# A change to a kernel

A Trainium2 kernel in raw Bass. Each change is traced through the code before it is run; then its result is given, and at the end why.

## The inputs

From the reference program:

~~~python
kernel_name = 'mk_seq_preln_d2_jaxref_r8_3e2ecb'
~~~

The reference program's inputs, by name, type and shape:

~~~text
L0_attn_inputs: float32 [4, 512, 128]
L0_attn_A: float32 [128]
L0_attn_BC: float32 [128, 128]
L0_ffn_wqkv: float32 [2, 128, 1536]
L0_ffn_q_scale: float32 [2, 64]
L0_ffn_k_scale: float32 [2, 64]
L0_ffn_wo: float32 [2, 512, 128]
L0_ffn_ln_g: float32 [2, 128]
L0_ffn_ln_b: float32 [2, 128]
L0_ffn_w1: float32 [2, 128, 682]
L0_ffn_b1: float32 [2, 682]
L0_ffn_w2: float32 [2, 341, 128]
L0_ffn_b2: float32 [2, 128]
L1_attn_Wq: float32 [128, 128]
L1_attn_bq: float32 [128]
L1_attn_Wk: float32 [128, 128]
L1_attn_bk: float32 [128]
L1_attn_Wv: float32 [128, 1024]
L1_attn_bv: float32 [1024]
L1_attn_gamma: float32 [128]
L1_attn_beta: float32 [128]
L1_ffn_gate_w: float32 [128, 32]
L1_ffn_shared_gate_w: float32 [128, 256]
L1_ffn_shared_up_w: float32 [128, 256]
L1_ffn_shared_down_w: float32 [256, 128]
L1_ffn_routed_gate_w: float32 [32, 128, 256]
L1_ffn_routed_up_w: float32 [32, 128, 256]
L1_ffn_routed_down_w: float32 [32, 256, 128]
~~~

## The kernel

This version passes the check below. Parts that the changes do not touch are left out, as marked.

~~~python
import concourse.bass as bass
from concourse import mybir
from contextlib import ExitStack
FP = mybir.dt.float32
BF = mybir.dt.bfloat16
I32 = mybir.dt.int32
U32 = mybir.dt.uint32
ALU = mybir.AluOpType
ACT = mybir.ActivationFunctionType
AX = mybir.AxisListType
P = 128
BATCH, SEQ = 4, 512
TOK = BATCH * SEQ
NT = SEQ // P
TILES = TOK // P
PAIRS = BATCH // 2
EPS = 1e-5
BANK = 512
LAYERS, HEADS, DH, WIN = 2, 8, 64, 64
# ... lines 20 to 24 left out
VW = DH + 1
H1, DK = 8, 16
GRP = 8
VG = P // GRP
PARTS = 6
RUNS = ((0, 0, 0, 3), (3, 0, 1, 2), (5, 0, 2, 1))
LEAD = 22
KS = PARTS * DK
NSH = 3
EXP, INTER = 32, 256
# ... lines 35 to 42 left out
def after(it, per_pair, n):
    return it * per_pair + max(n, 0) + 1
# ... lines 45 to 52 left out
def build(nc, A, out):
    with ExitStack() as ctx:
# ... lines 55 to 61 left out
        region_r = sb("region_r", [P, 2 * 4096])
        used = {}
        def part(region, width, dt=FP):
            at = used.get(region.name, 0)
# ... lines 66 to 89 left out
        xr = sb("xr", [P, TILES, P])
# ... lines 91 to 108 left out
        mv = sb("mv", [P, NT, 2])
        rstd = sb("rstd", [P, NT])
        ssum = sb("ssum", [P, 2 * HEADS])
        ssum_c = sb("ssum_c", [P, 2 * HEADS])
        var_eps = sb("var_eps", [P, NT])
        eps = sb("eps", [P, NT])
        neg_half = sb("neg_half", [P, 2 * HEADS])
        rnorm = sb("rnorm", [P, 2 * HEADS])
        length = part(region_a, 2 * HEADS)
        root = part(region_a, 2 * HEADS)
        newton = part(region_a, 2 * HEADS)
# ... lines 120 to 122 left out
        def stack(region, at):
            return region[:, at:at + H1 * SEQ // 2].bitcast(BF).rearrange("p (h t) -> p h t", h=H1)
        half_st = H1 * SEQ // 2
        qst = [stack(region_b, 0), stack(region_b, half_st), stack(region_r, 0)]
        kst = [stack(region_b, 2 * half_st), stack(region_b, 3 * half_st), stack(region_r, half_st)]
        pt = [region_r[:, 4096 + i * 2048:4096 + (i + 1) * 2048].rearrange("p (h t) -> p h t", h=4) for i in range(2)]
# ... lines 129 to 135 stand in the diff
              rot_b[:, :].rearrange("p (t h g) -> p t h g", t=NT, h=H1),
              region_a[:, V1_AT:V1_AT + 1024].rearrange("p (t h g) -> p t h g", t=NT, h=H1)]
        at_sb = [oT[i][:, :, :].rearrange("p c t -> p (c t)") for i in range(2)]
        att = y[1]
        ones_f = sb("ones_f", [P, EXP])
        sel = sb("sel", [P, 2, 2 * (VG + 1)])
        gate_w = hT[1][:, 384:384 + EXP]
        gb1 = sb("gb1", [P, 2])
        bqk = sb("bqk", [P, 2])
        mneg = [sb(f"mneg{i}", [P, H1 * NT]) for i in range(2)]
        shift_r = hT[1][0:H1 * NT, 0:P]
        shift_p = hT[1][0:H1 * NT, P:P + NSH * P // 2].bitcast(BF).rearrange("p (r t) -> p r t", r=NSH)
# ... lines 148 to 151 left out
        wgu = region_a[:, :].rearrange("p (e n) -> p e n", e=EXP)
        wd = region_d[:, 0:EXP * IC * P].rearrange("p (e c n) -> p e c n", e=EXP, c=IC)
        h_m = region_b[:, half_st:2 * half_st].rearrange("p (t c) -> p t c", t=TILES)
        hT_m = region_b[:, 3 * half_st:4 * half_st]
        lg_sb = y[0][:, :, :].rearrange("p t c -> p (t c)")
        sg, su = region_r[:, 0:256], region_r[:, 256:512]
        sd = region_r[:, 512:768].rearrange("p (c n) -> p c n", c=IC)
        consts, tri_f = region_r[:, 768:896], region_r[:, 896:1024]
        tri = region_r[:, 1024:1088].bitcast(BF)
        ones_b = region_r[:, 1088:1152].bitcast(BF)
        hot = region_r[:, 1152:1408].bitcast(BF).rearrange("p (t e) -> p t e", t=TILES)
        silu_s = [region_b[:, 4096 + i * 512:4608 + i * 512] for i in range(2)]
        act_s = [region_b[:, at:at + 1024].rearrange("p (c t) -> p c t", c=IC) for at in (5120, 9344)]
        y_g = region_b[:, 0:2048].rearrange("p (t c) -> p t c", t=TILES)
        m1, m2 = region_r[:, 2048:2560], region_r[:, 2560:3072]
        m3 = region_r[0:1, 3072:3072 + (LOOP_TILES + AHEAD) * EXP]
        xs_in_sb = [region_r[:, 5120 + i * P:5120 + (i + 1) * P] for i in range(AHEAD)]
        xsT = [region_r[:, 5632 + i * P:5632 + (i + 1) * P] for i in range(2)]
        silu_r = [region_r[:, 5888 + i * INTER:5888 + (i + 1) * INTER] for i in range(2)]
        act_r = [region_r[:, 6400 + i * INTER:6400 + (i + 1) * INTER] for i in range(2)]
        actT = [region_r[:, 6912 + i * INTER:6912 + (i + 1) * INTER] for i in range(2)]
        ys = [region_r[:, 7424 + i * P:7424 + (i + 1) * P] for i in range(AHEAD)]
        rmax, rev2, esc, score, slot_f = (region_b[:, 8608 + i * TILES:8608 + (i + 1) * TILES] for i in range(5))
        slot_i = region_b[:, 8688:8704].bitcast(U32)
        ntile, incl, base_e = (region_b[:, 8704 + i * EXP:8704 + (i + 1) * EXP] for i in range(3))
# ... lines 177 to 180 left out
        base_c = region_r[:, 0:NT * 2 * DH].rearrange("p (t z d) -> p t z d", t=NT, z=2)
        base_s = region_r[:, 512:1024].rearrange("p (t z d) -> p t z d", t=NT, z=2)
        scales = region_r[:, 1024:1024 + LAYERS * 4 * DH].rearrange("p (l c z d) -> p l c z d", l=LAYERS, c=2, z=2)
        mask_f = region_r[:, 2048:2048 + 2 * P].rearrange("p (m k) -> p m k", m=2)
        ps = ctx.enter_context(nc.psum_tensor("ps", [P, 8 * BANK], FP))
        def bank(n, width=BANK, of=1):
            return ps[:, n * BANK:n * BANK + width * of]
        S = {n: sem(n) for n in (
            "x_in", "small_in", "w_in", "tabs", "idn", "zero_p", "masks",
            "ln_turn", "norm_turn", "v_turn", "ln_stats", "ln_mv", "ln_eps", "ln_rstd", "ln_out",
            "xnT_mm", "scanned", "bc_mm", "x1", "y_in", "yT_mm", "hT_lo", "hT_hi",
            "qk_mm", "v_mm", "squared", "ssq", "ssq_c", "length", "root", "newton", "rnormed", "normed", "rot_a", "rot_bb", "rotated",
            "v_sb", "qkT_mm", "qkT_sb", "s_mm", "smax", "diffed", "pT_mm", "exped", "o_mm",
            "o_rec", "o_norm", "oT_mm", "oT_sb", "wo_mm", "y_att", "hs_top", "based_y", "based", "hnT_mm", "hnT_sb",
            "up_mm", "gelued", "acted", "down_mm", "y_out", "stored")}
# ... lines 196 to 202 stand in the diff
        M = {n: sem("moe_" + n) for n in (
            "zeros", "zeroed", "w_gu", "w_d", "w_in", "w_gate", "lg_sb", "tri", "hT_mm", "hT_sb", "logits", "step", "rmax", "esc", "hot",
            "rank_mm", "slots", "scaled", "up_mm", "silu", "acted", "down_mm", "x4s", "scattered",
            "sp_turn", "xT_mm", "xT_sb", "gu_mm", "r_silu", "r_act", "actT_mm", "actT_sb", "y_mm", "y_sb", "x4")}
        xs_in = [sem(f"moe_xs_in{i}") for i in range(AHEAD)]
        gathered = [sem(f"moe_gathered{i}") for i in range(BATCH)]
        ys_out = [sem(f"moe_ys_out{i}") for i in range(AHEAD)]
        block = ctx.enter_context(nc.Block())
        def experts(engine, step):
            with engine.Fori(0, PASSES - 1) as i:
                for r in range(AHEAD):
                    step(i, r, False)
            for r in range(AHEAD):
# ... lines 216 to 226 stand in the diff
                    yield "shift", 0, 0
                if m in early:
                    yield *early[m], 0
            for g in range(n):
                yield "probs", g // 16, g % 16
                m = g + LEAD
                if m < n:
                    yield "max", m // 16, m % 16
                if m % 16 == 0 and 16 < m <= n:
# ... lines 236 to 251 stand in the diff
            return 2 * l + s
        def ut(l, s, t):
            return 4 * unit(l, s) + t
# ... lines 255 to 258 left out
        NLN = 8
        def z_pad(v):
            return v[:, :, :, :].rearrange("p t h g -> p (t h g)")
        def xr_tiles(it, s):
            return xr[:, bass.ds(it * (2 * NT) + s * NT, NT), :]
        @block.sync
        def _(sp):
            sp.dma_start(xr[:, :, :], A["x"].rearrange("(t p) c -> p t c", p=P)).then_inc(S["x_in"], 16)
            loads = [(a_col[:, :], A["a"]), (bc_w[:, :], A["bc"]), (base_c, A["tab_c"]), (base_s, A["tab_s"]),
                     (mask_f, A["mask"]), (ln_gb[:, :, :], A["ln_gb"]), (b1[:, :, :, :], A["b1"])]
            for dst, src in loads:
                sp.dma_start(dst, src).then_inc(S["small_in"], 16)
            sp.dma_start(scales, A["scales"].partition_broadcast(P)).then_inc(S["small_in"], 16)
            sp.dma_start(b2[:, :, :], A["b2"].partition_broadcast(P)).then_inc(S["small_in"], 16)
            for l in range(LAYERS):
                sp.dma_start(wqkv[l], A["wqkv"][l, :, :]).then_inc(S["w_in"], 16)
# ... lines 275 to 284 stand in the diff
                         zeros.unsqueeze(1).to_broadcast([P, n_z, ZEROS])).then_inc(M["zeroed"], 16)
            with sp.Fori(0, PAIRS) as it:
                for l in range(LAYERS):
                    for s in range(2):
                        sp.wait_ge(S["v_sb"], after(it, NUT, ut(l, s, 3) + 1))
# ... lines 290 to 293 left out
                    for s in range(2):
                        sp.wait_ge(S["y_att"], after(it, NU, unit(l, s) + 1))
                        h = P // 2
# ... lines 297 to 302 stand in the diff
            chunks = gu_chunks[:14] + [("down", 8 * c) for c in range(4)] + gu_chunks[14:]
            for what, b, i in l1_steps():
                k, g = b % 3, 16 * b + i
                if what == "probs" and g % 3 == 1 and chunks:
                    kind, e0 = chunks.pop(0)
                    sp.wait_ge(T["ex"], g)
                    if (kind, e0) == ("gu", 28):
                        sp.wait_ge(T["pv"], 8 * (BATCH - 1))
                        sp.wait_ge(T["v_sb"], BATCH)
                    if kind == "gu":
                        sp.dma_start(wgu[:, e0:e0 + 2, :], A["wgu"][:, e0:e0 + 2, :]).then_inc(M["w_gu"], 16)
                    else:
                        sp.dma_start(wd[:, e0:e0 + 8, :, :], A["wd"][:, e0:e0 + 8, :, :]).then_inc(M["w_d"], 16)
                if what == "probs" and g == 52:
                    sp.wait_ge(T["f_mm"], 48)
# ... lines 318 to 323 stand in the diff
                    for z in range(2):
                        sp.wait_ge(T["parts"], 2 * b + z + 1)
                        sp.dma_start(parts_dram[z, :, :, :].rearrange("r p t -> p r t"), qk_parts[z]).then_inc(T["stored"], 16)
                if what == "load":
                    sp.wait_ge(T["stored"], 32 * (b + 1))
                    if b >= 3:
                        sp.wait_ge(T["f_mm"], 16 * (b - 2))
                    for row, at_q, at_k, n in RUNS:
                        for z, (st, at) in enumerate(((qst, at_q), (kst, at_k))):
                            sp.dma_start(st[k][row * DK:(row + n) * DK, :, :],
                                         parts_dram[z, at:at + n, :, :].rearrange("r (d h) t -> (r d) h t", h=H1))\
                              .then_inc(st_in[k], 16)
                if what == "shift":
                    sp.wait_ge(T["ms_sb"], b + 1)
                    for j in range(NSH):
                        sp.dma_start(qst[k][KS + j:KS + j + 1, :, :].rearrange("p h (q t) -> p (h q) t", q=NT),
# ... lines 340 to 359 left out
            for b in range(BATCH):
                sp.wait_ge(M["x4"], b + 1)
                rows = out[b * SEQ:(b + 1) * SEQ, :].rearrange("(t p) c -> p t c", p=P)
                sp.dma_start(rows, xr[:, b * NT:(b + 1) * NT, :]).then_inc(S["stored"], 16)
            for r in range(AHEAD):
                sp.wait_ge(xs_in[r], 16 * (PASSES + (r < XT)))
            sp.wait_ge(S["stored"], 16 * BATCH)
        @block.gpsimd
        def _(pool):
# ... lines 369 to 377 left out
            g.memset(neg_half[:, :], -0.5).then_inc(S["idn"], 1)
# ... lines 379 to 383 left out
            with pool.Fori(0, PAIRS) as it:
                def power(n):
                    pool.wait_ge(S["ln_mv"], after(it, NLN, n + 1))
                    g.tensor_tensor(var_eps[:, 0:NT], mv[:, :, 1], eps[:, 0:NT], ALU.add).then_inc(S["ln_eps"], 1)
                    pool.wait_ge(S["ln_eps"], after(it, NLN, n + 1))
                    g.tensor_tensor(rstd[:, :], var_eps[:, 0:NT], neg_half[:, 0:NT], ALU.pow)\
                     .then_inc(S["ln_rstd"], 1)
# ... lines 391 to 393 left out
                for l in range(LAYERS):
# ... lines 395 to 399 left out
                    def refine(u):
                        n = UT * l + u
                        pool.wait_ge(S["root"], after(it, NUT, n + 1))
                        g.tensor_tensor(newton, root, root, ALU.mult).then_inc(S["newton"], 1)
                        pool.wait_ge(S["newton"], after(it, 3 * NUT, 3 * n + 1))
                        g.tensor_tensor(newton, newton, ssum_c[:, :], ALU.mult).then_inc(S["newton"], 1)
                        pool.wait_ge(S["newton"], after(it, 3 * NUT, 3 * n + 2))
                        pool.sem_inc(S["norm_turn"], 1)
                        g.tensor_scalar(newton, newton, -0.5, 1.5, ALU.mult, ALU.add).then_inc(S["newton"], 1)
                        pool.wait_ge(S["newton"], after(it, 3 * NUT, 3 * n + 3))
                        g.tensor_tensor(rnorm[:, :], newton, root, ALU.mult).then_inc(S["rnormed"], 1)
                    def rotate_half(u, half):
                        t, n = u % NT, UT * l + u
                        src = qn[n % 2].rearrange("p (z h j d) -> p z h j d", z=2, h=HEADS, j=2)[:, :, :, 1 - half, :]
                        dst = rotb[n % 2].rearrange("p (z h j d) -> p z h j d", z=2, h=HEADS, j=2)[:, :, :, half, :]
                        tab = tab_s[:, l, t, :, half * 32:half * 32 + 32].unsqueeze(2).to_broadcast([P, 2, HEADS, 32])
                        g.tensor_tensor(dst, src, tab, ALU.mult).then_inc(S["rot_bb"], 1)
# ... lines 417 to 429 left out
                    for s in range(2):
# ... lines 431 to 434 left out
                        last = g.tensor_tensor(ybase[:, :, :], y[s][:, :, :], bb, ALU.add)
                        if l == LAYERS - 1:
                            last.then_inc(S["based_y"], 1)
                            pool.wait_ge(S["based_y"], after(it, 2, s + 1))
# ... lines 439 to 463 stand in the diff
                        g.tensor_tensor(qk_f[z], qk_f[z], part_of(z, 0), ALU.subtract).then_inc(T["rest"], 1)
# ... lines 465 to 472 stand in the diff
            for t in range(TILES):
                g.indirect_dma_start(out=xs_dram[:, :], out_offset=bass.IndirectOffsetOnAxis(ap=slot_i[:, t:t + 1], axis=0),
                                     in_=h_m[:, t, :], in_offset=None).then_inc(M["scattered"], 16)
# ... lines 476 to 482 left out
        def _(a):
# ... lines 484 to 487 left out
            with a.Fori(0, PAIRS) as it:
                for l in range(LAYERS):
                    def lower_half(s):
                        a.wait_ge(S["yT_mm"], after(it, NU, unit(l, s) + 1))
                        act_(hT[s][0:64, :], ps[0:64, 5 * BANK:6 * BANK], ACT.Copy).then_inc(S["hT_lo"], 1)
# ... lines 493 to 502 left out
                    for u in range(UT):
                        s, t, n = u // NT, u % NT, UT * l + u
                        a.wait_ge(S["qk_mm"], after(it, NUT, n + 1))
                        a.wait_ge(S["ssq"], after(it, NUT, n))
                        act_(sq, bank((n % 2) * 2, of=2), ACT.Square).then_inc(S["squared"], 1)
                        a.wait_ge(S["v_mm"], after(it, NUT, n + 1))
                        act_(v_al[s][:, t, :, 0:DH], bank(4).rearrange("p (h d) -> p h d", h=HEADS),
                             ACT.Copy).then_inc(S["v_sb"], 1)
# ... lines 511 to 533 left out
                    for m in range(2 * HC):
                        n = HC * unit(l, 0) + m
                        a.wait_ge(S["up_mm"], after(it, HC * NU, n + 1))
                        a.wait_ge(S["acted"], after(it, HC * NU, n))
                        act_(gel[:, :], ps[0:HW, ((5, 1)[m % 2]) * BANK:((5, 1)[m % 2] + 1) * BANK], ACT.Gelu,
# ... lines 539 to 546 stand in the diff
                    if b:
                        a.wait_ge(T["v_mm"], b)
                    act_(xn1[:, :], bank(l1_bank[what, b, i]), ACT.Identity, scale=gb1[:, 0:1], bias=gb1[:, 1:2])\
                        .then_inc(T["xn_sb"], 1)
                if what == "qk":
                    a.wait_ge(T["qk_mm"], b + 1)
                    if b:
                        a.wait_ge(T["parts"], 2 * b)
                        a.wait_ge(T["stored"], 32 * b)
                    for z, scale in enumerate((DK ** -0.5, 1.0)):
                        src = bank(l1_bank[what, b, i] + z)
                        act_(qk_f[z], src, ACT.Identity, scale=scale, bias=bqk[:, z:z + 1])
                        last = act_(part_of(z, 0), src, ACT.Identity, scale=scale, bias=bqk[:, z:z + 1])
                        last.then_inc(T["part"], 1)
                if what == "split":
                    for z in range(2):
                        a.wait_ge(T["rest"], 2 * b + z + 1)
                        act_(part_of(z, 1), qk_f[z], ACT.Copy).then_inc(T["part"], 1)
                if what == "probs":
# ... lines 566 to 568 left out
                    dst = pt[(i // 2) % 2][:, (i % 2) * 2:(i % 2) * 2 + 2, :].rearrange("p h t -> p (h t)")
                    act_(dst, bank(l1_bank[what, b, i], of=2), ACT.Exp).then_inc(T["ex"], 1)
                if (what, i) == ("probs", 10) or what == "end":
                    hg = int(what == "end")
                    a.wait_ge(T["pv"], 8 * b + 4 * (hg + 1))
# ... lines 574 to 580 stand in the diff
            act_(esc, rmax, ACT.Exp, scale=-1.0).then_inc(M["esc"], 1)
            for n in range(BATCH * IC):
                a.wait_ge(M["up_mm"], n + 1)
                if n >= 2:
# ... lines 585 to 609 left out
            back_sb(0, 0)
            experts(a, act_step)
        @block.vector
        def _(v):
# ... lines 614 to 620 stand in the diff
                last.then_inc(S["ln_stats"], 1)
                v.wait_ge(S["ln_stats"], after(it, NLN, n + 1))
                v.sem_inc(S["ln_turn"], 1)
# ... lines 624 to 635 stand in the diff
            v.wait_ge(S["small_in"], 9 * 16)
            for m in range(2):
                d.tensor_copy(mask_b[:, m, :], mask_f[:, m, :])
            for l in range(LAYERS):
                for z in range(2):
                    d.tensor_tensor(tab_c[:, l, :, z, :], base_c[:, :, z, :],
# ... lines 642 to 652 stand in the diff
            v.wait_ge(S["x_in"], 16)
            with v.Fori(0, PAIRS) as it:
                for s in range(2):
                    norm(it, ln_front(0, s), xr_tiles(it, s), y[s])
                for s in range(2):
                    v.wait_ge(S["xnT_mm"], after(it, 2, s + 1))
                    d.tensor_tensor_scan(hT_scan[s], a_col[:, 0:1].to_broadcast([P, SEQ]), bank(6 + s), 0.0,
                                         ALU.mult, ALU.add).then_inc(S["scanned"], 1)
                for s in range(2):
                    v.wait_ge(S["bc_mm"], after(it, 2, s + 1))
                    d.tensor_tensor(xr_tiles(it, s), xr_tiles(it, s), bank(2 + s).rearrange("p (t c) -> p t c", t=NT),
                                    ALU.add).then_inc(S["x1"], 1)
                    v.wait_ge(S["x1"], after(it, 2, s + 1))
                    norm(it, ln_front(1, s), xr_tiles(it, s), y[s])
                for l in range(LAYERS):
                    def upper_half(s):
                        v.wait_ge(S["yT_mm"], after(it, NU, unit(l, s) + 1))
                        d.tensor_copy(hT[s][64:P, 1:SEQ], ps[64:P, 5 * BANK:6 * BANK - 1]).then_inc(S["hT_hi"], 1)
                    def squares_sum(u):
                        v.wait_ge(S["squared"], after(it, NUT, UT * l + u + 1))
                        d.tensor_reduce(ssum[:, :], sq.rearrange("p (h d) -> p h d", d=DH), AX.X, ALU.add)\
                         .then_inc(S["ssq"], 1)
                    def normalise(u):
                        t, n = u % NT, UT * l + u
                        qk = bank((n % 2) * 2, of=2)
# ... lines 678 to 680 left out
                        d.tensor_tensor(qn[n % 2].rearrange("p (h d) -> p h d", d=DH), qk.rearrange("p (h d) -> p h d", d=DH),
# ... lines 682 to 696 left out
                    def rotate(u):
# ... lines 698 to 700 left out
                        d.tensor_tensor(rot[u % HEADS_LAG], rot[u % HEADS_LAG], rotb[n % 2], ALU.add).then_inc(S["rotated"], 1)
                    def scores_out(u):
# ... lines 703 to 705 left out
                        d.tensor_reduce(smx[n % 2][:, :], sc, AX.X, ALU.max).then_inc(S["smax"], 1)
# ... lines 707 to 720 left out
                    def y_att(s):
                        v.wait_ge(S["wo_mm"], after(it, NU, unit(l, s) + 1))
                        d.tensor_tensor(y[s][:, :, :], y[s][:, :, :], bank(2 + s).rearrange("p (t c) -> p t c", t=NT),
                                        ALU.add).then_inc(S["y_att"], 1)
# ... lines 725 to 731 left out
                    def gated_l0(m):
# ... lines 733 to 735 left out
                        d.scalar_tensor_tensor(out=act[m // HC][:, m % HC, :], in0=ps[0:HW, b0 * BANK:(b0 + 1) * BANK],
                                               scalar=b1[:, l, 0, m % HC:m % HC + 1], in1=gel[:, :], op0=ALU.add,
                                               op1=ALU.mult).then_inc(S["acted"], 1)
                    def y_out(s):
                        v.wait_ge(S["down_mm"], after(it, NU, unit(l, s) + 1))
                        v.wait_ge(S["based"], after(it, NU, unit(l, s) + 1))
                        dst = y[s][:, :, :] if l < LAYERS - 1 else xr_tiles(it, s)
                        d.tensor_tensor(dst, ybase[:, :, :], bank(2 + s).rearrange("p (t c) -> p t c", t=NT),
                                        ALU.add).then_inc(S["y_out"], 1)
# ... lines 745 to 773 left out
                    norm_hs(1)
                    for m in range(1, 2 * HC):
                        gated_l0(m)
# ... lines 777 to 790 stand in the diff
                    if b >= 3:
                        v.wait_ge(T["pv"], 8 * (b - 2))
                    d.tensor_tensor(v1[b % 3][:, :, :, 0:VG], bank(l1_bank[what, b, i]).rearrange("p (t h g) -> p t h g", t=NT, h=H1),
                                    bvg.rearrange("p (h g) -> p h g", h=H1).unsqueeze(1).to_broadcast([P, NT, H1, VG]),
                                    ALU.add).then_inc(T["v_sb"], 1)
                if what == "max":
# ... lines 797 to 799 left out
                    d.tensor_reduce(mneg[b % 2][:, 2 * i:2 * i + 2], bank(l1_bank[what, b, i], of=2)
                                    .rearrange("p (q t) -> p q t", q=2), AX.X, ALU.max, negate=True).then_inc(T["mx"], 1)
                if what == "shift":
                    v.wait_ge(T["ms_mm"], b + 1)
                    if b:
                        v.wait_ge(sh_in[(b - 1) % 3], 16 * NSH * ((b - 1) // 3 + 1))
                    src = ps[0:H1 * NT, l1_bank[what, b, i] * BANK:l1_bank[what, b, i] * BANK + P]
                    d.tensor_copy(shift_p[:, 0, :], src).then_inc(T["ms_part"], 1)
                    v.wait_ge(T["ms_part"], 3 * b + 1)
                    d.tensor_tensor(shift_r[:, :], src, shift_p[:, 0, :], ALU.subtract).then_inc(T["ms_part"], 1)
# ... lines 810 to 813 left out
                if what == "end":
                    o = bank(6, of=2).rearrange("p (b n) -> p b n", b=2)[:, :, 0:16 * (VG + 1)]\
                        .rearrange("p b (j g) -> p b j g", j=16)
                    v.wait_ge(T["sel_mm"], b + 1)
                    d.reciprocal(arec[:, :, :], o[:, :, :, VG]).then_inc(T["rec"], 1)
                    v.wait_ge(T["rec"], b + 1)
                    d.tensor_tensor(att[:, :, :].rearrange("p t c -> p (t c)").rearrange("p (b j g) -> p b j g", b=2, j=16),
                                    o[:, :, :, 0:VG], arec[:, :, :].unsqueeze(3).to_broadcast([P, 2, 16, VG]), ALU.mult)\
                     .then_inc(T["att"], 1)
# ... lines 823 to 837 stand in the diff
            d.tensor_copy(tri, tri_f).then_inc(M["tri"], 1)
            steps = [0]
            def link(ins):
# ... lines 841 to 845 left out
            v.wait_ge(M["lg_sb"], BATCH)
            v.wait_ge(T["pv"], 8 * BATCH)
            lg = te(lg_sb)
            d.tensor_reduce(rmax, lg, AX.X, ALU.max).then_inc(M["rmax"], 1)
            v.wait_ge(M["rmax"], 1)
            link(d.tensor_tensor(te(m1), lg, rmax.unsqueeze(2).to_broadcast([P, TILES, EXP]), ALU.is_equal))
            link(d.tensor_tensor(te(m2), te(m1), consts[:, 0:EXP].unsqueeze(1).to_broadcast([P, TILES, EXP]), ALU.mult))
            link(d.tensor_reduce(rev2, te(m2), AX.X, ALU.max))
            d.tensor_tensor(hot, te(m2), rev2.unsqueeze(2).to_broadcast([P, TILES, EXP]), ALU.is_equal).then_inc(M["hot"], 1)
            v.wait_ge(M["esc"], 1)
            link(d.tensor_scalar(score, esc, 1.0, None, ALU.add))
            link(d.reciprocal(score, score))
            d.tensor_tensor(h_m, h_m, score.unsqueeze(2).to_broadcast([P, TILES, P]), ALU.mult).then_inc(M["scaled"], 1)
            v.wait_ge(M["rank_mm"], 1)
            cnt = bank(1)[:, 0:EXP]
            link(d.tensor_tensor(m1.rearrange("p (e k) -> p e k", e=EXP), cnt.unsqueeze(2).to_broadcast([P, EXP, TILES]),
                                 consts[:, EXP:EXP + TILES].unsqueeze(1).to_broadcast([P, EXP, TILES]), ALU.is_gt))
            link(d.tensor_reduce(ntile, m1.rearrange("p (e k) -> p e k", e=EXP), AX.X, ALU.add))
            link(d.tensor_tensor_scan(incl, ones_f[:, :], ntile, 0.0, ALU.mult, ALU.add))
            link(d.tensor_tensor(base_e, incl, ntile, ALU.subtract))
            link(d.scalar_tensor_tensor(out=te(m1), in0=base_e.unsqueeze(1).to_broadcast([P, TILES, EXP]), scalar=float(P),
# ... lines 867 to 875 left out
            d.tensor_scalar(exp_of, exp_of_f, float(EXP - 1), None, ALU.min).then_inc(M["slots"], 1)
            for b in range(BATCH):
# ... lines 878 to 885 left out
                xb = xr[:, b * NT:(b + 1) * NT, :]
                d.tensor_tensor(xb, xb, bank(6).rearrange("p (t c) -> p t c", t=NT), ALU.add).then_inc(M["x4s"], 1)
# ... lines 888 to 903 left out
            for b in range(BATCH):
                v.wait_ge(gathered[b], 16 * NT)
                xb = xr[:, b * NT:(b + 1) * NT, :]
                d.tensor_tensor(xb, xb, y_g[:, b * NT:(b + 1) * NT, :], ALU.add).then_inc(M["x4"], 1)
        @block.tensor
        def _(pe):
            mm, tr = nc.tensor.matmul, nc.tensor.transpose
# ... lines 911 to 915 left out
            pe.wait_ge(S["w_in"], 8 * 16)
            with pe.Fori(0, PAIRS) as it:
                for s in range(2):
                    pe.wait_ge(S["ln_out"], after(it, NLN, ln_front(0, s) + 1))
# ... lines 920 to 929 left out
                for l in range(LAYERS):
                    def stream_T(s):
# ... lines 932 to 936 left out
                        if l == 0:
                            pe.wait_ge(S["ln_out"], after(it, NLN, ln_front(1, s) + 1))
# ... lines 939 to 943 left out
                    def project_qkv(u):
# ... lines 945 to 955 left out
                        mm(bank((n % 2) * 2 + 1), lhs, wqkv[l][:, INNER:2 * INNER], start=True, stop=True)\
                            .then_inc(S["qk_mm"], 1)
                        pe.wait_ge(S["v_sb"], after(it, NUT, n))
                        mm(bank(4), lhs, wqkv[l][:, 2 * INNER:3 * INNER], start=True, stop=True).then_inc(S["v_mm"], 1)
# ... lines 960 to 990 left out
                    def probs_T(u):
                        n = UT * l + u
                        pe.wait_ge(S["diffed"], after(it, NUT, n + 1))
                        if u == 0:
                            pe.wait_ge(S["v_sb"], after(it, NUT, UT * (l + 1)))
# ... lines 996 to 999 left out
                    def values(u):
# ... lines 1001 to 1007 left out
                        for w in range(2):
                            vals = (v_off if w == 0 else v_al)[s]
                            for h in range(HEADS):
                                c0 = (6 + h // 4) * BANK + (h % 4) * VW
# ... lines 1012 to 1030 left out
                    def normed_T(s):
                        pe.wait_ge(S["ln_out"], after(it, NLN, ln_ffn(l, s) + 1))
# ... lines 1033 to 1080 left out
                    for m in range(2 * HC):
                        up_l0(m)
                        if m == HC - 1:
                            normed_T(1)
# ... lines 1085 to 1091 stand in the diff
                pe.wait_ge(*ring[at])
                ring[at] = reader
                return 2 * at
            def values1(b, i):
                hg, kt = i // 4, i % 4
                pe.wait_ge(T["ex"], 16 * b + 2 * i + 2)
                if kt == 0:
                    if b:
                        pe.wait_ge(T["att"], b)
                    if i == 0:
                        pe.wait_ge(T["v_sb"], b + 1)
                for h in range(4):
                    last = mm(ps[32 * h:32 * (h + 1), (6 + hg) * BANK:(7 + hg) * BANK],
                              v1[b % 3][:, kt, 4 * hg + h, :], pt[i % 2][:, h, :], start=(kt == 0), stop=(kt == NT - 1),
                              skip_group_check=True)
                last.then_inc(T["pv"], 1)
            for what, b, i in l1_steps():
# ... lines 1109 to 1115 stand in the diff
                if what == "qk":
                    n0 = pair_of_banks(what, b, i, (T["part"], 4 * b + 2))
                    pe.wait_ge(T["xn_sb"], b + 1)
                    mm(bank(n0), wq, xn1[:, :], start=True, stop=True)
# ... lines 1120 to 1125 stand in the diff
                if what == "max":
                    n0 = pair_of_banks(what, b, i, (T["mx"], 16 * b + i + 1))
                    if i == 0:
                        pe.wait_ge(st_in[k], 16 * 2 * len(RUNS) * (b // 3 + 1))
                    h = i // 2
                    for j in range(2):
                        q0 = ((i % 2) * 2 + j) * P
                        last = mm(bank(n0 + j), qst[k][0:KS, h, q0:q0 + P], kst[k][0:KS, h, :], start=True, stop=True)
                    last.then_inc(T["d_mm"], 1)
                if what == "shift":
                    n0 = pair_of_banks(what, b, i, (T["ms_sb"], b + 1))
                    pe.wait_ge(T["mx"], 16 * (b + 1))
                    tr(ps[0:H1 * NT, n0 * BANK:n0 * BANK + P], mneg[b % 2][:, :], ident[:, :]).then_inc(T["ms_mm"], 1)
# ... lines 1139 to 1144 stand in the diff
                        last = mm(bank(n0 + j), kst[k][0:KS + NSH, h0 + j, kt * P:(kt + 1) * P],
                                  qst[k][0:KS + NSH, h0 + j, :], start=True, stop=True)
# ... lines 1147 to 1163 stand in the diff
                        values1(b, 7)
                    for hg in range(2):
                        pe.wait_ge(T["at_sb"], 2 * b + hg + 1)
                        cols = at_sb[hg].rearrange("p (r l) -> p r l", l=GRP)
                        for par in range(2):
                            for l in range(GRP):
                                dst = ps[64 * par:64 * par + 64, (6 + hg) * BANK:(6 + hg) * BANK + 16 * (VG + 1)]\
                                    .rearrange("p (j l g) -> p j l g", j=2, l=GRP)[:, :, l, :]
                                last = mm(dst, cols[:, :, l], sel[:, par, :].rearrange("p (j g) -> p j g", j=2),
                                          start=True, stop=True)
                    last.then_inc(T["sel_mm"], 1)
            pe.wait_ge(T["x3"], BATCH)
            pe.wait_ge(M["w_in"], 5 * 16)
            pe.wait_ge(T["ex"], 16 * BATCH)
            def shared(b):
                for c in range(IC):
# ... lines 1180 to 1182 left out
                    for z, w in enumerate((sg, su)):
                        last = mm(bank(2 + 2 * (n % 2) + z), w[:, c * P:(c + 1) * P], hT_m[:, b * SEQ:(b + 1) * SEQ],
# ... lines 1185 to 1198 left out
            for t in range(TILES - 1):
                rest = TILES - 1 - t
# ... lines 1201 to 1238 left out
            pe.wait_ge(M["x4s"], BATCH)
# ... lines 1240 to 1331 left out
~~~

## The check

Each version is built for the chip and then run in the instruction-level simulator with its race detector on. The run must end, and the outputs must be finite and agree with the reference within bounds. A version can fail by a data race, a semaphore race, a deadlock, NaN or inf, wrong values, a read of memory that it has not written, or a refusal by the build. The simulator fills memory that was never written with NaN and refuses most reads of bytes that still belong to an earlier tile.

## Change 1, to the kernel above

~~~diff
--- before.py
+++ after.py
@@ -129,7 +129,7 @@
         qk_parts = [region_b[:, 4 * half_st + i * 768:4 * half_st + (i + 1) * 768].bitcast(BF)
                     .rearrange("p (r t) -> p r t", r=3) for i in range(2)]
         wq, wk, wvg, bvg = (part(region_a, P) for _ in range(4))
-        wv_raw, bv_raw = region_r[:, 4096:5120], region_r[:, 5120:6144]
+        wv_raw, bv_raw = region_r[:, 2048:3072], region_r[:, 3072:4096]
         z1, xn1 = y[0], hT[0]
         qk_f = [pts[0][:, i * 4:(i + 1) * 4, :].rearrange("p h q -> p (h q)") for i in range(2)]
         v1 = [pts[1][:, :, :].rearrange("p h q -> p (h q)").rearrange("p (t h g) -> p t h g", t=NT, h=H1),
@@ -196,7 +196,7 @@
         v_off_in = [sem(f"v_off_in{s}") for s in range(2)]
         hs_in = [sem(f"hs_in{s}") for s in range(2)]
         T = {n: sem("l1_" + n) for n in (
-            "w_in", "wv", "zero", "ones", "xn_mm", "xn_sb", "qk_mm", "qk_sb", "v_mm", "v_sb", "part", "rest", "parts", "stored",
+            "w_in", "wv_in", "wv", "q_bias", "vv", "zero", "ones", "xn_mm", "xn_sb", "qk_mm", "qk_sb", "v_mm", "v_sb", "part", "rest", "parts", "stored",
             "d_mm", "mx", "ms_mm", "ms_part", "ms_sb", "f_mm", "ex", "pv", "at_sb", "sel_mm", "rec", "att", "x3")}
         st_in = [sem(f"l1_st_in{i}") for i in range(3)]
         sh_in = [sem(f"l1_sh_in{i}") for i in range(3)]
@@ -216,11 +216,15 @@
                 step(PASSES - 1, r, True)
         def l1_steps():
             n = BATCH * 16
-            for b in range(2):
-                for what in ("pre", "qk", "split", "load", "val"):
-                    yield what, b, 0
-            early = {1: ("pre", 2), 3: ("qk", 2), 5: ("split", 2), 6: ("load", 2), 7: ("val", 2), 9: ("pre", 3),
-                     11: ("qk", 3), 13: ("split", 3)}
+            for what, b in (("stat", 0), ("pre", 0), ("stat", 1), ("qk", 0), ("sums", 0), ("val", 0), ("pre", 1),
+                            ("split", 0), ("load", 0), ("stat", 2), ("qk", 1), ("val", 1), ("split", 1), ("load", 1),
+                            ("pre", 2)):
+                yield what, b, 0
+            early = {1: ("qk", 2), 3: ("val", 2), 4: ("split", 2), 5: ("load", 2), 6: ("stat", 3), 8: ("pre", 3),
+                     10: ("qk", 3), 12: ("split", 3)}
+            late = {17: (("load", 3), ("val", 3)), 35: (("rstat", 0),), 36: (("rpre", 0),), 37: (("rstat", 1),),
+                    38: (("route", 0), ("rpre", 1)), 40: (("route", 1),), 51: (("rstat", 2),), 53: (("rpre", 2),),
+                    55: (("route", 2),)}
             for m in range(LEAD):
                 yield "max", m // 16, m % 16
                 if m == 16:
@@ -236,16 +240,13 @@
                     yield "shift", m // 16 - 1, 0
                 if g % 16 == 1 and g > 16:
                     yield "end", g // 16 - 1, 0
-                if g == 17:
-                    yield "load", 3, 0
-                    yield "val", 3, 0
-                if g in (36, 40, 52):
-                    yield "route", (36, 40, 52).index(g), 0
-            yield "end", BATCH - 1, 0
-            yield "route", BATCH - 1, 0
+                for what, b in late.get(g, ()):
+                    yield what, b, 0
+            for what in ("end", "rstat", "rpre", "route"):
+                yield what, BATCH - 1, 0
         l1_bank, turn = {}, 0
         for what, b, i in l1_steps():
-            if what not in ("end", "split", "load"):
+            if what in ("pre", "qk", "val", "max", "shift", "probs", "rpre", "route"):
                 l1_bank[what, b, i] = 2 * (turn % 3)
                 turn += 1
         def unit(l, s):
@@ -275,10 +276,9 @@
                 sp.dma_start(wo[l], A["wo"][l, :, :].rearrange("(c p) n -> p c n", p=P)).then_inc(S["w_in"], 16)
                 sp.dma_start(w1[l], A["w1"][l, :, :, :, :]).then_inc(S["w_in"], 16)
                 sp.dma_start(w2[l][0:HW], A["w2"][l, :, :, :].rearrange("c p n -> p c n")).then_inc(S["w_in"], 16)
-            for dst, src in ((wv_raw, A["wv"]), (wq, A["wq"]), (wk, A["wk"]), (gb1[:, :], A["gb1"]), (bqk[:, :], A["bqk"]),
+            for dst, src in ((wq, A["wq"]), (wk, A["wk"]), (gb1[:, :], A["gb1"]), (bqk[:, :], A["bqk"]),
                              (sel[:, :, :], A["sel"])):
                 sp.dma_start(dst, src).then_inc(T["w_in"], 16)
-            sp.dma_start(bv_raw, A["bv"].partition_broadcast(P)).then_inc(T["w_in"], 16)
             sp.wait_ge(M["zeros"], 1)
             n_z = SLOT_ROWS // ZEROS
             sp.dma_start(xs_dram.rearrange("(p r) c -> p (r c)", p=P).rearrange("p (n z) -> p n z", z=ZEROS),
@@ -297,6 +297,8 @@
                         sp.dma_start(hs[s][1:P, :, h:P], y[s][0:P - 1, :, h:P]).then_inc(hs_in[s], 16)
                         sp.dma_start(hs[s][0:1, 1:NT, h:P], y[s][P - 1:P, 0:NT - 1, h:P]).then_inc(hs_in[s], 16)
             sp.wait_ge(S["y_out"], after(PAIRS, NU, 0))
+            sp.dma_start(wv_raw, A["wv"]).then_inc(T["wv_in"], 16)
+            sp.dma_start(bv_raw, A["bv"].partition_broadcast(P)).then_inc(T["wv_in"], 16)
             sp.dma_start(gate_w, A["gate"]).then_inc(M["w_gate"], 16)
             sp.wait_ge(M["zeroed"], 16)
             gu_chunks = [("gu", 2 * c) for c in range(EXP // 2)]
@@ -318,6 +320,8 @@
                     for dst, src in ((consts, A["consts"]), (tri_f, A["tri"]), (sg, A["sg"]), (su, A["su"]),
                                      (sd, A["sd"].rearrange("(c p) n -> p c n", p=P))):
                         sp.dma_start(dst, src).then_inc(M["w_in"], 16)
+                if what == "load" and b == 2:
+                    sp.wait_ge(T["wv"], 1)
                 if what == "split":
                     if b:
                         sp.wait_ge(st_in[(b - 1) % 3], 16 * 2 * len(RUNS) * ((b - 1) // 3 + 1))
@@ -439,25 +443,30 @@
                             last = g.tensor_tensor(ybase[:, :, :], ybase[:, :, :], xr_tiles(it, s), ALU.add)
                         last.then_inc(S["based"], 1)
             pool.wait_ge(S["y_out"], after(PAIRS, NU, 0))
-            def power1(n):
-                pool.wait_ge(S["ln_mv"], after(PAIRS, NLN, n + 1))
-                g.tensor_tensor(var_eps[:, 0:NT], mv[:, :, 1], eps[:, 0:NT], ALU.add).then_inc(S["ln_eps"], 1)
-                pool.wait_ge(S["ln_eps"], after(PAIRS, NLN, n + 1))
-                g.tensor_tensor(rstd[:, :], var_eps[:, 0:NT], neg_half[:, 0:NT], ALU.pow).then_inc(S["ln_rstd"], 1)
-            for k in range(3):
-                g.memset(kst[k][KS:KS + NSH, :, :], 1.0).then_inc(T["ones"], 1)
-                pool.wait_ge(T["ones"], k + 1)
-            g.memset(z_pad(v1[0]), 0.0).then_inc(T["zero"], 1)
-            g.memset(z_pad(v1[1]), 0.0).then_inc(T["zero"], 1)
-            pool.wait_ge(M["zeroed"], 16)
-            g.memset(z_pad(v1[2]), 0.0).then_inc(T["zero"], 1)
-            pool.wait_ge(T["zero"], 3)
-            for i in range(3):
-                g.memset(v1[i][:, :, :, VG:VG + 1], 1.0).then_inc(T["zero"], 1)
             for what, b, i in l1_steps():
-                if what == "pre":
-                    for r in range(2):
-                        power1(2 * b + r)
+                if what == "stat":
+                    n = b
+                    pool.wait_ge(S["ln_mv"], after(PAIRS, NLN, n + 1))
+                    g.tensor_tensor(var_eps[:, 0:NT], mv[:, :, 1], eps[:, 0:NT], ALU.add).then_inc(T["vv"], 1)
+                    pool.wait_ge(T["vv"], 2 * b + 1)
+                    g.tensor_tensor(var_eps[:, 0:NT], var_eps[:, 0:NT], eps[:, 0:NT], ALU.mult).then_inc(T["vv"], 1)
+                    pool.wait_ge(T["vv"], 2 * b + 2)
+                    g.tensor_tensor(var_eps[:, 0:NT], var_eps[:, 0:NT], mv[:, :, 1], ALU.add).then_inc(S["ln_eps"], 1)
+                    pool.wait_ge(S["ln_eps"], after(PAIRS, NLN, n + 1))
+                    g.tensor_tensor(rstd[:, :], var_eps[:, 0:NT], neg_half[:, 0:NT], ALU.pow).then_inc(S["ln_rstd"], 1)
+                if (what, b) == ("stat", 0):
+                    for k in range(3):
+                        if k == 2:
+                            pool.wait_ge(M["zeroed"], 16)
+                        g.memset(z_pad(v1[k]), 0.0).then_inc(T["zero"], 1)
+                    pool.wait_ge(T["zero"], 3)
+                    for k in range(3):
+                        g.memset(v1[k][:, :, :, VG:VG + 1], 1.0).then_inc(T["zero"], 1)
+                if (what, b) == ("split", 1):
+                    pool.wait_ge(S["ln_rstd"], after(PAIRS, NLN, 3))
+                    for k in range(3):
+                        g.memset(kst[k][KS:KS + NSH, :, :], 1.0).then_inc(T["ones"], 1)
+                        pool.wait_ge(T["ones"], k + 1)
                 if what == "split":
                     for z in range(2):
                         pool.wait_ge(T["part"], 4 * b + z + 1)
@@ -465,8 +474,12 @@
                     for z in range(2):
                         pool.wait_ge(T["part"], 4 * b + z + 3)
                         g.tensor_tensor(part_of(z, 2), qk_f[z], part_of(z, 1), ALU.subtract).then_inc(T["parts"], 1)
-                if what == "route":
-                    power1(2 * BATCH + b)
+                if what == "rstat":
+                    n = BATCH + b
+                    pool.wait_ge(S["ln_mv"], after(PAIRS, NLN, n + 1))
+                    g.tensor_tensor(var_eps[:, 0:NT], mv[:, :, 1], eps[:, 0:NT], ALU.add).then_inc(S["ln_eps"], 1)
+                    pool.wait_ge(S["ln_eps"], after(PAIRS, NLN, n + 1))
+                    g.tensor_tensor(rstd[:, :], var_eps[:, 0:NT], neg_half[:, 0:NT], ALU.pow).then_inc(S["ln_rstd"], 1)
             pool.wait_ge(M["slots"], 1)
             pool.wait_ge(M["scaled"], 1)
             pool.wait_ge(M["zeroed"], 16)
@@ -539,8 +552,8 @@
                              bias=b1[:, l, 1, m % HC:m % HC + 1]).then_inc(S["gelued"], 1)
                         if m == HC - 1:
                             normed_sb(1)
-            a.wait_ge(T["w_in"], 7 * 16)
-            a.wait_ge(T["wv"], 2)
+            a.wait_ge(T["w_in"], 5 * 16)
+            a.wait_ge(T["q_bias"], 1)
             for what, b, i in l1_steps():
                 if what == "pre":
                     a.wait_ge(T["xn_mm"], b + 1)
@@ -574,7 +587,7 @@
                     if b:
                         a.wait_ge(T["sel_mm"], b)
                     act_(at_sb[hg], bank(6 + hg), ACT.Copy).then_inc(T["at_sb"], 1)
-                if what == "route":
+                if what == "rpre":
                     a.wait_ge(M["hT_mm"], b + 1)
                     act_(hT_m[:, b * SEQ:(b + 1) * SEQ], bank(l1_bank[what, b, i]), ACT.Copy).then_inc(M["hT_sb"], 1)
             a.wait_ge(M["rmax"], 1)
@@ -614,7 +627,7 @@
             d = nc.vector
             for name in COUNTED["DVE"]:
                 v.sem_inc(S[name], 1)
-            def norm(it, n, src, dst):
+            def norm_stats(it, n, src):
                 v.sem_inc(S["ln_turn"], 1)
                 for t in range(NT):
                     last = d.bn_stats(stats[:, t, :], src[:, t, :])
@@ -624,12 +637,16 @@
                 for t in range(NT):
                     last = d.bn_aggr(mv[:, t, :], stats[:, t, :])
                 last.then_inc(S["ln_mv"], 1)
+            def norm_apply(it, n, src, dst):
                 v.wait_ge(S["ln_mv"], after(it, NLN, n + 1))
                 v.wait_ge(S["ln_rstd"], after(it, NLN, n + 1))
                 for t in range(NT):
                     last = d.tensor_scalar(dst[:, t, :], src[:, t, :], mv[:, t, 0:1], rstd[:, t:t + 1],
                                            ALU.subtract, ALU.mult)
                 last.then_inc(S["ln_out"], 1)
+            def norm(it, n, src, dst):
+                norm_stats(it, n, src)
+                norm_apply(it, n, src, dst)
             d.memset(ones_f[:, :], 1.0)
             for s in range(2):
                 d.memset(hT[s][64:P, 0:1], 0.0)
@@ -642,11 +659,6 @@
                                     scales[:, l, 0, z, :].unsqueeze(1).to_broadcast([P, NT, DH]), ALU.mult)
                     last = d.tensor_tensor(tab_s[:, l, :, z, :], base_s[:, :, z, :],
                                            scales[:, l, 1, z, :].unsqueeze(1).to_broadcast([P, NT, DH]), ALU.mult)
-            v.wait_ge(T["w_in"], 7 * 16)
-            d.tensor_reduce(wvg, wv_raw.rearrange("p (c j) -> p c j", j=GRP), AX.X, ALU.add)
-            d.tensor_reduce(bvg, bv_raw.rearrange("p (c j) -> p c j", j=GRP), AX.X, ALU.add).then_inc(T["wv"], 1)
-            d.tensor_scalar(bqk[:, 0:1], bqk[:, 0:1], DK ** -0.5, None, ALU.mult).then_inc(T["wv"], 1)
-            v.wait_ge(T["wv"], 2)
             v.wait_ge(S["idn"], 2)
             last = d.tensor_copy(ident_b[:, :], ident[:, :]).then_inc(S["tabs"], 1)
             v.wait_ge(S["tabs"], 1)
@@ -777,14 +789,22 @@
                         if m == HC:
                             y_out(0)
                     y_out(1)
+            v.wait_ge(T["w_in"], 5 * 16)
+            d.tensor_scalar(bqk[:, 0:1], bqk[:, 0:1], DK ** -0.5, None, ALU.mult).then_inc(T["q_bias"], 1)
             for what, b, i in l1_steps():
+                xb = xr[:, b * NT:(b + 1) * NT, :]
+                if what == "stat":
+                    if b:
+                        v.wait_ge(S["ln_out"], after(PAIRS, NLN, b))
+                    norm_stats(PAIRS, b, xb)
                 if what == "pre":
                     if b:
                         v.wait_ge(T["xn_mm"], b)
-                    xb = xr[:, b * NT:(b + 1) * NT, :]
-                    norm(PAIRS, 2 * b, xb, z1)
-                    v.wait_ge(S["ln_out"], after(PAIRS, NLN, 2 * b + 1))
-                    norm(PAIRS, 2 * b + 1, z1, z1)
+                    norm_apply(PAIRS, b, xb, z1)
+                if what == "sums":
+                    v.wait_ge(T["wv_in"], 32)
+                    d.tensor_reduce(wvg, wv_raw.rearrange("p (c j) -> p c j", j=GRP), AX.X, ALU.add)
+                    d.tensor_reduce(bvg, bv_raw.rearrange("p (c j) -> p c j", j=GRP), AX.X, ALU.add).then_inc(T["wv"], 1)
                 if what == "val":
                     v.wait_ge(T["v_mm"], b + 1)
                     v.wait_ge(T["zero"], 6)
@@ -823,15 +843,19 @@
                     v.wait_ge(T["att"], b + 1)
                     xb = xr[:, b * NT:(b + 1) * NT, :]
                     d.tensor_tensor(xb, xb, att[:, :, :], ALU.add).then_inc(T["x3"], 1)
-                if what == "route":
+                if what == "rstat":
+                    v.wait_ge(T["x3"], b + 1)
+                    v.wait_ge(S["ln_out"], after(PAIRS, NLN, BATCH + b))
+                    norm_stats(PAIRS, BATCH + b, xb)
+                if what == "rpre":
                     if b == 0:
                         v.wait_ge(T["f_mm"], 32)
                         v.wait_ge(T["xn_mm"], BATCH)
-                    v.wait_ge(T["x3"], b + 1)
-                    norm(PAIRS, 2 * BATCH + b, xr[:, b * NT:(b + 1) * NT, :], h_m[:, b * NT:(b + 1) * NT, :])
+                    norm_apply(PAIRS, BATCH + b, xb, h_m[:, b * NT:(b + 1) * NT, :])
+                if what == "route":
                     v.wait_ge(M["logits"], b + 1)
                     n = NT * EXP
-                    at = (l1_bank[what, b, i] + 1) * BANK
+                    at = l1_bank[what, b, i] * BANK
                     d.tensor_copy(lg_sb[:, b * n:(b + 1) * n], ps[:, at:at + n]).then_inc(M["lg_sb"], 1)
             v.wait_ge(M["w_in"], 5 * 16)
             d.memset(ones_b, 1.0)
@@ -1085,7 +1109,7 @@
                         if m == HC:
                             down_l0(0)
                     down_l0(1)
-            pe.wait_ge(T["ones"], 3)
+            pe.wait_ge(T["w_in"], 5 * 16)
             ring = [(S["y_out"], after(PAIRS, NU, 0))] * 3
             def pair_of_banks(what, b, i, reader):
                 at = l1_bank[what, b, i] // 2
@@ -1109,7 +1133,7 @@
                 k = b % 3
                 if what == "pre":
                     n0 = pair_of_banks(what, b, i, (T["xn_sb"], b + 1))
-                    pe.wait_ge(S["ln_out"], after(PAIRS, NLN, 2 * b + 2))
+                    pe.wait_ge(S["ln_out"], after(PAIRS, NLN, b + 1))
                     for t in range(NT):
                         last = tr(bank(n0)[:, t * P:(t + 1) * P], z1[:, t, :], ident[:, :])
                     last.then_inc(T["xn_mm"], 1)
@@ -1120,6 +1144,7 @@
                     mm(bank(n0 + 1), wk, xn1[:, :], start=True, stop=True).then_inc(T["qk_mm"], 1)
                 if what == "val":
                     n0 = pair_of_banks(what, b, i, (T["v_sb"], b + 1))
+                    pe.wait_ge(T["wv"], 1)
                     for t in range(NT):
                         last = mm(bank(n0)[:, t * P:(t + 1) * P], xn1[:, t * P:(t + 1) * P], wvg, start=True, stop=True)
                     last.then_inc(T["v_mm"], 1)
@@ -1139,6 +1164,7 @@
                 if what == "probs":
                     n0 = pair_of_banks(what, b, i, (T["ex"], 16 * b + i + 1))
                     if i == 0:
+                        pe.wait_ge(T["ones"], 3)
                         pe.wait_ge(sh_in[k], 16 * NSH * (b // 3 + 1))
                     kt, h0 = (i % 8) // 2, 4 * (i // 8) + 2 * (i % 2)
                     for j in range(2):
@@ -1147,17 +1173,19 @@
                     last.then_inc(T["f_mm"], 1)
                     if i % 2 == 0 and (b or i):
                         values1(*divmod(8 * b + i // 2 - 1, 8))
-                if what == "route":
-                    n0 = pair_of_banks(what, b, i, (M["lg_sb"], b + 1))
-                    pe.wait_ge(S["ln_out"], after(PAIRS, NLN, 2 * BATCH + b + 1))
+                if what == "rpre":
+                    n0 = pair_of_banks(what, b, i, (M["hT_sb"], b + 1))
+                    pe.wait_ge(S["ln_out"], after(PAIRS, NLN, BATCH + b + 1))
                     for t in range(NT):
                         last = tr(bank(n0)[:, t * P:(t + 1) * P], h_m[:, b * NT + t, :], ident[:, :])
                     last.then_inc(M["hT_mm"], 1)
+                if what == "route":
+                    n0 = pair_of_banks(what, b, i, (M["lg_sb"], b + 1))
                     pe.wait_ge(M["w_gate"], 16)
                     pe.wait_ge(M["hT_sb"], b + 1)
                     for t in range(NT):
                         c0 = b * SEQ + t * P
-                        last = mm(bank(n0 + 1)[:, t * EXP:(t + 1) * EXP], hT_m[:, c0:c0 + P], gate_w, start=True, stop=True)
+                        last = mm(bank(n0)[:, t * EXP:(t + 1) * EXP], hT_m[:, c0:c0 + P], gate_w, start=True, stop=True)
                     last.then_inc(M["logits"], 1)
                 if what == "end":
                     if b == BATCH - 1:
~~~

### Trace

1. Diff, in order.
 - `wv_raw`/`bv_raw` move from `region_r[4096:6144]` to `[2048:4096]`.
 - Semaphores `wv_in`, `q_bias` and `vv` are new.
 - `l1_steps` gains `stat`, `sums`, `rstat` and `rpre`, and is reordered.
 - The bank list gains `rpre`.
 - SP drops two early loads (w_in is now 5), issues them after `y_out`, and `load 2` waits on `wv`.
 - Pool: one fused rstd per batch, with the v1 and kst memsets moved.
 - ACT: waits renamed; the copy moves to `rpre`.
 - DVE: `norm` is split, `sums` is moved, and the route copy reads `l1_bank` instead of `l1_bank + 1`.
 - PE: the `ones` wait moves to `probs`, `val` waits on `wv`, and `route` splits into `rpre` (transposes) and `route` (logits in `bank(n0)`).

2. New home of `wv_raw`. `half_st` = 8*512/2 = 2048, so `kst[2]` is `region_r[2048:4096]`, exactly the new range. First write: SP after `S["y_out"], after(PAIRS, NU, 0)`. Read: DVE `sums` after `wv_in` 32. Could pool's memset of rows 96:99 hit it before the read? Pool waits at `("split", 1)` for `ln_rstd` after(PAIRS, NLN, 3) = 20, the third rstd here. That needs DVE `stat 2`, which follows `val 0` in DVE order; `val 0` waits `v_mm` 1, and PE increments that only after `T["wv"], 1`. Ordered. The row load is closed by `if what == "load" and b == 2: sp.wait_ge(T["wv"], 1)`.

3. Could a layer-0 tensor share those bytes and still be needed? The kernel before the change already overwrote rows 0:96 with load 2, while `qk_f` and `v1` stay live past load 2, so neither lies there. The region_r tables (`mask_f` at 2048:2304) are consumed before the loop.

4. Fused rstd. The first norm gives variance v/(v+e) and mean 0, so the two scales combine to (v + e(v+e))^-0.5. Code: `var_eps = v+e`, `*eps`, `+ v`, then `pow`. Equal. `vv` takes 2 increments per batch, with waits at 2b+1 and 2b+2: 1,2 up to 7,8. `ln_eps` takes one. Counts match.

5. Reuse of `mv`, `stats` and `rstd`. `stat 1` waits `ln_out` for 1 apply, `stat 2` for 2, `stat 3` (m=6) for 3; `pre 2` is in the head list. `rstat 0` waits for 4 and `rstat 1` (g=37) for 5, after `rpre 0` (g=36). `rstat 2` (g=51) waits for 6, after `rpre 1` (g=38). `rstat 3` waits for 7, after `rpre 2` (g=53). Each apply waited `ln_rstd`, so pool's read of `mv` is over too. Same-engine read-after-write does not rest on the queue: the Trainium skill's Vector page says it needs a semaphore, and `ln_stats` and `ln_mv` are those.

6. Does `stat` read `xr` before the last `y_out` lands? Batches 0 and 1 were written in it=0. `stat 2` follows `v_mm` 1, and PE had waited `y_out` through `ring`. Closed.

7. Deadlock in the head. DVE: stat0, pre0, stat1, sums, val0, pre1, stat2. PE: pre0, qk0, val0 (wv), pre1. ACT: pre0, qk0, pre1 (v_mm 1), split0, qk1 (parts 2, stored 32). Pool: stat0, memsets, stat1, split0, stat2, ones, split1. SP: split0, load0, split1 (st_in of load 0). Every wait points to an earlier list position or to earlier work of the same step. In the tail, `x3` 2 comes from `end 1` at g=33, before `rstat 1` at g=37; `x3` 3 comes from g=49, before g=51. No cycle.

8. `xn1` overwrite. val0 < pre1, val1 < pre2, val2 (m=3) < pre3 (m=8), and ACT waits `v_mm` b. `val 3` at g=17 reads the last `xn1`. Fine.

9. `ones`. `max` reads only `0:KS`; rows KS..KS+2 are read in `probs`, which waits `T["ones"], 3`. Loads fill rows 0:96, disjoint from the memset. `zero` still reaches 6 before `val`.

10. `bqk` is scaled after w_in 80 (wq, wk, gb1, bqk, sel), and ACT waits `q_bias`. `lg_sb` over `z1`: `rpre 0` waits `xn_mm` 4. `h_m` over `qst[1]`: f_mm 32. Closed.

11. PSUM ring inside the loop. Pairs rotate 0,1,2 and each reuse waits for the stored reader: `hT_sb` for rpre, `lg_sb` for route. The DVE reads `at = l1_bank*BANK`, where PE now writes. Consistent.

12. PSUM after the loop, where the ring no longer guards. Steps with a bank before the change: 12 + 64 + 4 + 64 + 4 = 148; last index 147, 147 % 3 = 0, so route 3 had banks 0,1 and its logits lay in bank 1. Now 152 steps: last index 151, 151 % 3 = 1, so route 3's logits lie in bank 2, and rpre 3 (index 150) is in bank 0.

13. Who writes bank 2 next? `shared`: `mm(bank(2 + 2 * (n % 2) + z), ...)`, banks 2,3 for n=0 and 4,5 for n=1. Waits printed before it: `T["x3"]`, `M["w_in"]`, `T["ex"], 16 * BATCH`. `ex` 64 covers probs 62 and 63, the old last users of pairs 1 and 2. None covers `d.tensor_copy(lg_sb[...], ps[:, at:at + n])`, which starts on `logits` 4. `x3` 4 was reached before `rstat 3`, and `hT_sb` 4 before the logits matmul. So once PE has issued the logits it can write bank 2 while the DVE reads it. The Trainium skill's PSUM page names this a collision, and the overwrite also ruins the last logits.

14. Could a left-out line order them? The two calls into banks 2 to 5 need no earlier reader for n=0,1, and the waits above are those the first call needs. The calls and the `hot` wait stand in left-out lines. `rank_mm` into bank 1 must follow `hot`, hence `lg_sb`; if `shared(0)` also followed it, the hazard would close. The DVE consumes `rank_mm` before its `x4s` work, so early up-projections are the natural filler, but this is not printed.

15. Weighing. Arithmetic, counts, SBUF reuse and progress all close. The one opening is bank 2: the last logits moved from bank 1 into a bank that `shared` writes under waits that do not include `lg_sb`. The forecast is a data race between PE and DVE on bank 2, tempered by the unseen call order.

Verdict before the run: it fails with a data race (chance of passing: 42 in 100).

### Result

The version passed the check.

## Why change 1 passed

A near version failed with a data race:

~~~text
RaceCondition: Serialization hazard (Pool instruction with Q7 core 6 writing SBUF partitions 96-111 then Pool instruction with Q7 core 0 writing SBUF partitions 96-111): the earlier instruction is Pool instruction #308 and engine Pool is only synchronized with Pool instructions through #307 when the current instruction issues; two Q7 cores both reading, or both writing, the same 16 SBUF partitions at the same time can corrupt data and hang the Pool engine (seen on trn2 hardware). Make the Pool engine wait for the earlier instruction's completion before it issues the current one.
Earlier instruction:
[cut]
~~~

From that version to this one:

~~~diff
--- before.py
+++ after.py
@@ -464,4 +464,5 @@
                         g.memset(v1[k][:, :, :, VG:VG + 1], 1.0).then_inc(T["zero"], 1)
                 if (what, b) == ("split", 1):
+                    pool.wait_ge(S["ln_rstd"], after(PAIRS, NLN, 3))
                     for k in range(3):
                         g.memset(kst[k][KS:KS + NSH, :, :], 1.0).then_inc(T["ones"], 1)
~~~

Pool's shifted memset is where the near version failed. The new `l1_steps` order makes Pool run `stat 2` and then, at `("split", 1)`, `g.memset(kst[k][KS:KS + NSH, :, :], 1.0)`. KS is 96, so this operand starts at partition 96 and its core 0 writes partitions 96-111. The instruction just before it is the `ALU.pow` into `rstd[:, :]`, which starts at 0, so its core 6 writes those same partitions.

The near version had waited only for `ln_eps`, that is, for the instruction before the `pow`. This fits "only synchronized with Pool instructions through #307"; #308 is then the `pow`, and the one added line waits for exactly its completion. The added `pool.wait_ge(S["ln_rstd"], after(PAIRS, NLN, 3))` waits for 16 + 3 + 1 = 20, the third `pow` of this phase. `pool.wait_ge(T["ones"], k + 1)` then covers each memset, including the last one before the `split` work.

Before the change, Pool's `y_out` wait stood in front of these memsets, and DVE's `y_out` waits for Pool's `based`. The deciding rule, no two Q7 cores writing the same 16 partitions at once, comes from the message. The Trainium skill's GPSIMD page adds that consecutive Pool instructions are no barrier between cores.

On a chip. No chip run of this version is shown, and a pass in the simulator leaves that open.

The trace in hindsight. Step 2 quoted the `ln_rstd` wait but gave it the job of protecting `wv_raw`. Pool's own `ln_mv` wait in `stat 2` already gives that order. Step 9 checked the readers of rows 96:99 and that the loads do not touch them, but not the Pool instruction that runs just before the memset. Step 7 even listed Pool as "stat2, ones, split1", yet no step compared the start partitions of neighbouring Pool instructions: `rstd[:, :]` at 0, the memset at `KS`.

Steps 13 to 15 made bank 2 the finding. The bank count is right (152 steps, index 151, bank 2), but the race is not in the passing version. The calls of `shared` and its first waits are not printed, so the line that orders them cannot be named. Step 14 itself said so, yet its "need no earlier reader" and "natural filler" filled the gap with an assumption. On the printed lines this place stayed open and could not carry a forecast of a data race.

To carry over. When a reordering puts a Pool instruction that starts at another partition, here 96, behind one that starts at 0, check for a wait on the completion of the instruction directly before it; a wait on the one before that does not cover it.
